# A change to a kernel

A Trainium2 kernel in raw Bass. Each change is traced through the code before it is run; then its result is given, and at the end why.

## The inputs

From the reference program:

~~~python
kernel_name = 'mk_gps_d1_gnn_r8_5b1157'
~~~

The reference program's inputs, by name, type and shape:

~~~text
x: float32 [1250, 768]
src: int32 [40000]
dst: int32 [40000]
edge_type_3: int32 [40000]
L0_gnn_W1: float32 [3, 768, 768]
L0_gnn_q1: float32 [768, 4]
L0_gnn_k1: float32 [768, 4]
L0_gnn_b1: float32 [768]
L0_gnn_W2: float32 [3, 768, 768]
L0_gnn_q2: float32 [768, 1]
L0_gnn_k2: float32 [768, 1]
L0_gnn_b2: float32 [768]
L0_mix_W_qkv: float32 [768, 2304]
L0_mix_b_qkv: float32 [2304]
L0_mix_W_out: float32 [768, 768]
L0_mix_b_out: float32 [768]
L0_ffn_weight_t: int8 [768, 768]
L0_ffn_bias: float32 [768]
~~~

## The kernel

This version passes the check below. Parts that the changes do not touch are left out, as marked.

~~~python
from contextlib import ExitStack
import concourse.bass as bass
from concourse import mybir
F32 = mybir.dt.float32
F16 = mybir.dt.float16
BF16 = mybir.dt.bfloat16
I32 = mybir.dt.int32
I8 = mybir.dt.int8
U16 = mybir.dt.uint16
ALU = mybir.AluOpType
ACT = mybir.ActivationFunctionType
AX = mybir.AxisListType
ds = bass.ds
P = 128
N = 1250
D = 768
E = 40000
R = 3
H = 4
HD = D // H
K6 = D // P
NB = -(-N // P)
NPAD = NB * P
TAIL = N - (NB - 1) * P
WD = 42
WK = WD * R
NW = -(-N // WD)
ND = NW * WD
DB = 3 * WD
NDB = ND // DB
DTAIL = N - (NDB - 1) * DB
ET = 125
NT = E // ET
CW = 384
# ... lines 35 to 37 left out
V2_0 = U2 + 2
EARLY = 5
# ... lines 40 to 45 stand in the diff
WN = 21
NWN = ND // WN
KN = WN * R
QN = NB * KN
QH = QN // 2
NTAB = 64
# ... lines 52 to 60 stand in the diff
MAXG = -(-NT // TG)
AW = P + 2
A_STEP = 4096
MAGIC = 12582912.0
def build(nc, x, src, dst, et, W1, q1, k1, b1, W2, q2, k2, b2, Wqkv, bqkv, Wo, bo, wf, bf, W1t, W2t, out):
    ctx = ExitStack()
    with ctx:
# ... lines 68 to 71 left out
        def keep(name, shape, dt, size):
            n = size
            for s in shape[1:]:
                n *= s
            t = nc.alloc_sbuf_tensor_at(name, shape, dt, offset=used[0])
            used[0] += -(-n // 32) * 32
            return t
        def place(name, shape, dt, offset):
            return nc.alloc_sbuf_tensor_at(name, shape, dt, offset=base + KEEP + -(-offset // 32) * 32)
        ident = keep("ident", [P, P], F32, 4)
        ident16 = keep("ident16", [P, P], F16, 2)
        identb = keep("identb", [P, P], BF16, 2)
# ... lines 84 to 90 stand in the diff
        mv = keep("mv", [P, 2, 2], F32, 4)
        rstd = keep("rstd", [P, 2, 1], F32, 4)
        bq_col = keep("bq_col", [P, K6], F32, 4)
        cst = keep("cst", [P, 4], F32, 4)
# ... lines 95 to 97 left out
        tick = keep("tick", [P, 2], F32, 4)
        ones = keep("ones", [P, P], F32, 4)
        tabrow = keep("tabrow", [1, NTAB], I32, 4)
        wqk_hi = keep("wqk_hi", [P, K6, 2 * R * H], F16, 2)
        wqk_lo = keep("wqk_lo", [P, K6, 2 * R * H], F16, 2)
        wqk2_hi = keep("wqk2_hi", [P, K6, 2 * R], F16, 2)
        wqk2_lo = keep("wqk2_lo", [P, K6, 2 * R], F16, 2)
        codeT = keep("codeT", [P, NTP], F32, 4)
        sloT = keep("sloT", [P, NTP], F32, 4)
        zrow = keep("zrow", [P, QH], F16, 2)
        assert used[0] <= base + KEEP, used
        xt_hi = place("xt_hi", [P, K6, NPAD], F16, 0)
        xt_lo = place("xt_lo", [P, K6, NPAD], F16, 15360)
        wst = [place(f"wst{j}", [P, K6, CW], F32, 30720 + 9216 * j) for j in range(2)]
        w_hi = [place(f"w_hi{j}", [P, K6, CW], F16, 49152 + 4608 * j) for j in range(2)]
        w_lo = [place(f"w_lo{j}", [P, K6, CW], F16, 58368 + 4608 * j) for j in range(2)]
# ... lines 114 to 130 left out
        sel = place("sel", [2 * R * H, H, 2, R, WN], F32, 195840)
        kq = place("kq", [2 * R * H, NPAD], F32, 190720)
# ... lines 133 to 135 left out
        oh_q = place("oh_q", [P, TG, QN], F16, 190720)
        oh_p = place("oh_p", [P, TG, P], F16, 200800)
        cb = [place(f"cb{j}", [P, QN], U16, 185344 + 1280 * j) for j in range(2)]
        cc_ = [place(f"cc{j}", [P, QN], U16, 145408 + 1280 * j) for j in range(2)]
        ev = [place(f"ev{j}", [P, CW], F32, 67584 + 1536 * j) for j in range(2)]
        ev2 = [place(f"ev2_{j}", [P, 2, CW], F16, 67584 + 1536 * j) for j in range(2)]
        hn = [place(f"hn{j}", [P, NDB, CW], F32, 72288 + 15360 * j) for j in range(2)]
        kq2 = place("kq2", [2 * R, NPAD], F32, 82944)
        CT = place("CT", [P, NWN, NB, R, WN], U16, 127008)
        assert 127008 + NWN * QN * 2 <= 202900
# ... lines 146 to 153 stand in the diff
        tmm = place("tmm", [P, 3, 2], F32, 108832)
        tbc = place("tbc", [P, 3, 2, NTAB], F32, 108864)
        srow = place("srow", [NTAB, 2, NT], F32, 110400)
# ... lines 157 to 162 left out
        ltri = place("ltri", [NTAB, NTAB], F32, 118176)
        e_blk = place("e_blk", [P, 3, ET], F32, 118432)
# ... lines 165 to 171 stand in the diff
        mx = place("mx", [32, H, WD], F32, 113376)
        mx2 = place("mx2", [32, H, WD], F32, 114048)
        tq = place("tq", [32, 2, R * H, WD], F32, 114720)
        xrh = [place(f"xrh{j}", [P, R, NB, XH], F32, (72288, 0)[j]) for j in range(2)]
        qbc = [place(f"qbc{j}", [P, 2, ND], F32, 95456 + 10080 * j) for j in range(2)]
        vb = [place(f"vb{j}", [P, ND], F32, 23168 + 5056 * j) for j in range(2)]
# ... lines 178 to 185 left out
        qb2 = [place(f"qb2_{j}", [P, 2, R, GW], F32, 101568 + 6048 * j) for j in range(2)]
        v2 = [place(f"v2_{j}", [P, GW], F32, 113664 + 1024 * j) for j in range(2)]
# ... lines 188 to 211 left out
        ps = ctx.enter_context(nc.psum_tensor("ps", [P, 8, 512], F32))
        ps16 = ps[:, :, :].bitcast(F16)
        psb = ps[:, :, :].bitcast(BF16).rearrange("p b n -> p (b n)")
        def scratch(name, shape, dt):
            return nc.dram_tensor(name, shape, dt, kind="Internal").ap()
# ... lines 217 to 221 left out
        mb_d = scratch("mb_d", (NW, WK, ND), BF16)
# ... lines 223 to 228 left out
        def sub(t, i):
            v = t[:, ds(i, 1)]
            if len(v.shape) == 2:
                return v
            names = "abcd"[:len(v.shape) - 2]
            return v.rearrange(f"p o {' '.join(names)} -> p (o {names[0]}) {' '.join(names[1:])}")
# ... lines 235 to 247 left out
        w_lo_done = sem("w_lo_done")
        g_done = sem("g_done")
        g_free = sem("g_free")
# ... lines 251 to 267 left out
        acc_out = sem("acc_out")
# ... lines 269 to 272 left out
        ev_out = [sem(f"ev_out{j}") for j in range(2)]
        wqk_step = sem("wqk_step")
        kc_done = sem("kc_done")
        kc_free = sem("kc_free")
        kl_done = sem("kl_done")
        kr_done = sem("kr_done")
        kr_out = sem("kr_out")
# ... lines 280 to 288 left out
        sel_done = sem("sel_done")
        kb_mm = sem("kb_mm")
        kb_done = sem("kb_done")
# ... lines 292 to 298 left out
        ct_in = [sem(f"ct_in{j}") for j in range(2)]
        mt_done = sem("mt_done")
        mt_tr = sem("mt_tr")
        mb_done = sem("mb_done")
        mb_out = [sem(f"mb_out{j}") for j in range(2)]
        mk_step = sem("mk_step")
# ... lines 305 to 314 left out
        x_done = sem("x_done")
# ... lines 316 to 354 left out
        def weights_free(eng, c):
            if c < C_Q:
                eng.wait_ge(g_done, NB * (c + 1))
            elif c < C_O:
                eng.wait_ge(q_done, 3 * NRG * (c - C_Q + 1))
# ... lines 360 to 376 stand in the diff
            count = eng.snap((word >> 9) & 127, min_val=1, max_val=MAXG)
            first = eng.snap(word >> 16, min_val=0, max_val=NWN * MAXG)
            return tile0, count, first
# ... lines 380 to 387 left out
        def store_window(sp, w, stage, u):
            sp.wait_ge(ct_ev, w + 2)
            sp.dma_start(ct_d[:, ds(w, 1), :].rearrange("p o n -> p (o n)"), stage[u][:, :]).then_inc(ct_out[u], 16)
# ... lines 391 to 398 stand in the diff
                         ev[j][:, :].rearrange("p (h n) -> p h n", h=2)).then_inc(ev_out[j], 16)
        CH2 = [W2[r, :, c * CW:(c + 1) * CW].rearrange("(k p) n -> p k n", p=P) for r in range(R) for c in range(2)]
        C_Q, C_O, C_X = 4, 6, 8
        C_2 = C_X + 2 * R
        def weights_load(sp, m):
            sp.wait_ge(w_hi_done, C_X + m - 1)
            sp.wait_ge(w_lo_done, C_X + m - 1)
            sp.dma_start(wst[m % 2][:, :, :], CH[C_X + m]).then_inc(w_in[m % 2], 16)
# ... lines 407 to 413 left out
        def store_h(sp, h, parts=(0, 1)):
            for q in parts:
                b0, b1 = PARTS[q]
# ... lines 417 to 442 left out
        def _(sp):
# ... lines 444 to 504 left out
            for i in range(NB):
                for w in block_windows(i):
                    store_window(sp, w, cc_, (w - W_Q) % 2)
# ... lines 508 to 514 stand in the diff
            sp.wait_ge(xb_done, NB + 1)
            sp.wait_ge(ct_out[0], 16 * 36 + 16)
# ... lines 517 to 520 left out
            weights_load(sp, 1)
            for c in range(2):
                with sp.Fori(0, NB // 2) as ii:
                    for j in range(2):
# ... lines 525 to 569 stand in the diff
            for h in range(H):
                if h >= 2:
# ... lines 572 to 591 left out
                sp.dma_start(wst[m][:, :, :], CH2[m]).then_inc(w_in[m], 16)
            for q in range(2):
# ... lines 594 to 600 stand in the diff
                for r in range(R):
                    sp.dma_start(kbc2[u * KN + r * WN:u * KN + (r + 1) * WN, :],
                                 kq2_d[R + r, 0:ND].unsqueeze(0).to_broadcast([WN, ND])).then_inc(k2_in, 16)
            sp.dma_start(qr2[0:NW, :, :], kq2_d[0:R, 0:ND].rearrange("a (w d) -> w a d", d=WD)).then_inc(q2_in, 16)
# ... lines 605 to 656 left out
        def _(pool):
# ... lines 658 to 683 left out
            def w_lo_part(c):
                pool.wait_ge(w_hi_done, c + 1)
                pool.wait_ge(w_lo_done, c)
                if c >= 2:
                    weights_free(pool, c - 2)
                pool.tensor_tensor(w_lo[c % 2][:, :, :], wst[c % 2][:, :, :], w_hi[c % 2][:, :, :], ALU.subtract).then_inc(w_lo_done, 1)
# ... lines 690 to 702 left out
            pool.memset(sel[:, :, :, :, :], 0.0).then_inc(sel_done, 1)
            pool.wait_ge(sel_done, 1)
            for h in range(H):
                for u in range(2):
# ... lines 707 to 714 stand in the diff
                pool.memset(pf[j][:, ND:ND + 4], 0.0).then_inc(one_done, 1)
            pool.wait_ge(mm_done, H * R * NB + 2)
            pool.memset(xt_hi[:, :, ND:NPAD], 0.0)
            pool.memset(xt_lo[:, :, ND:NPAD], 0.0).then_inc(pad_done, 1)
# ... lines 719 to 747 left out
        def _(act):
            def w_hi_part(c):
                act.wait_ge(w_in[c % 2], 16 * (c // 2 + 1))
                if c >= 2:
                    weights_free(act, c - 2)
                act.activation(w_hi[c % 2][:, :, :], wst[c % 2][:, :, :], ACT.Copy).then_inc(w_hi_done, 1)
# ... lines 754 to 809 left out
            for i in range(NB):
                for hf in range(2):
                    act.wait_ge(y_tr, 2 * i + hf + 1)
                    act.activation(yt_hi[:, 3 * hf:3 * hf + 3, i * P:(i + 1) * P], ps[:, 2 + hf, 0:3 * P].rearrange("p (k n) -> p k n", k=3),
                                   ACT.Copy).then_inc(y_hi, 1)
                for w in block_windows(i):
                    late_out(w)
# ... lines 817 to 874 stand in the diff
                    act.wait_ge(hm_step, 2 * h + step // 3 + 1)
                    if h >= 1:
                        act.wait_ge(hf_done, 2 * h)
                    act.activation(he_e[0:DB, b0:b1, :], he_m[0:DB, b0:b1, :], ACT.Relu, scale=-1.0).then_inc(hx_step, 1)
# ... lines 879 to 891 left out
            def pair(i, ss, sums_of=None):
                a, n = i % R * H + i // R, i * NB + 2 * ss
                for j in range(2):
                    act.wait_ge(v_step, n + j + 1)
                    act.activation(tb[j][:, :], qbc[i % 2][:, 1, :], ACT.Exp, bias=sub(kcol_leak, 2 * ss + j)[:, a:a + 1]).then_inc(y_exp, 1)
                if sums_of is not None:
# ... lines 898 to 904 stand in the diff
                    act.wait_ge(qb_in[i % 2], 16 * (i // 2 + 1))
# ... lines 906 to 919 left out
            def ht_hi(hf):
                for k, b in enumerate(BLOCKS):
                    n = hf * NDB + k
                    act.wait_ge(tr_done, 2 * NB + n + 1)
                    act.activation(xt_hi[:, 3 * hf:3 * hf + 3, b * DB:(b + 1) * DB],
                                   ps[:, n % 4, 0:3 * DB].rearrange("p (k n) -> p k n", k=3), ACT.Copy).then_inc(th_done, 1)
            w_hi_part(C_2)
            ht_hi(0)
# ... lines 928 to 938 stand in the diff
                    for j in range(2):
                        n = (2 * R + m) * NB + 2 * ii + j
                        act.wait_ge(ev_out[j], 16 * ((2 * R + m) * NB // 2 + ii) + 16)
                        act.wait_ge(g_done, 6 * NB + n + 1)
                        act.activation(ev2[j][:, 1, :], ps[:, 6 + j, 0:CW], ACT.Copy).then_inc(xr_hi, 1)
# ... lines 944 to 983 left out
        def _(dve):
# ... lines 985 to 1070 left out
            with dve.Fori(0, NB // 2) as ii:
                for j in range(2):
                    row_stats(sub(X, 2 * ii + j), j, 2 * ii + j, mv[:, j, :])
                for j in range(2):
# ... lines 1075 to 1077 left out
                    dve.tensor_scalar(xn[j][:, :], sub(X, i), mv[:, j, 0:1], rstd[:, j, :], ALU.subtract, ALU.mult).then_inc(ln_done, 1)
                for j in range(2):
                    for hf in range(2):
                        lo_half(2 * ii + j, j, hf)
# ... lines 1082 to 1096 stand in the diff
                dve.wait_ge(w_lo_done, c)
                weights_free(dve, c - 2)
                dve.tensor_tensor(w_lo[c % 2][:, :, :], wst[c % 2][:, :, :], w_hi[c % 2][:, :, :], ALU.subtract).then_inc(w_lo_done, 1)
# ... lines 1100 to 1185 left out
            for i in range(NB):
# ... lines 1187 to 1195 left out
                if i >= NB - 2:
                    w_lo_part(C_O + i - (NB - 2))
            dve.wait_ge(wqk_step, 2)
            dve.tensor_tensor(wqk_lo[:, :, :], ps[:, 4, 0:K6 * 2 * R * H].rearrange("p (k n) -> p k n", k=K6), wqk_hi[:, :, :],
# ... lines 1200 to 1210 stand in the diff
                    with dve.Fori(i0, i1) as ii:
                        for j in range(2):
                            i = 2 * ii + j
                            dve.wait_ge(g_done, 4 * NB + c * NB + i + 1)
                            dve.tensor_tensor(sub(X, i)[:, c * CW:(c + 1) * CW], ps[:, 6 + j, 0:CW], sub(X, i)[:, c * CW:(c + 1) * CW],
# ... lines 1216 to 1241 stand in the diff
                dve.wait_ge(q_sem, q_count)
                dve.wait_ge(t_step, t0 + 1)
                qv = qr[0:NW, :, :].rearrange("p (r h) d -> p r h d", r=R)
# ... lines 1245 to 1268 left out
            def head_z(h, q):
                b0, b1 = PARTS[q]
# ... lines 1271 to 1328 left out
            def ht_lo(hf):
                for k, b in enumerate(BLOCKS):
                    n = hf * NDB + k
                    dve.wait_ge(th_done, 2 * NB + n + 1)
                    dve.tensor_tensor(xt_lo[:, 3 * hf:3 * hf + 3, b * DB:(b + 1) * DB],
                                      ps[:, n % 4, 0:3 * DB].rearrange("p (k n) -> p k n", k=3),
                                      xt_hi[:, 3 * hf:3 * hf + 3, b * DB:(b + 1) * DB], ALU.subtract).then_inc(tl_done, 1)
            ht_lo(0)
            for q in range(2):
# ... lines 1338 to 1344 stand in the diff
                    dve.wait_ge(k2_in, 96)
                with dve.Fori(0, NB // 2) as ii:
                    for j in range(2):
                        dve.wait_ge(xr_hi, m * NB + 2 * ii + j + 1)
                        dve.tensor_tensor(ev2[j][:, 0, :], ps[:, 6 + j, 0:CW], ev2[j][:, 1, :], ALU.subtract).then_inc(g_free, 1)
# ... lines 1350 to 1377 left out
            def weights_part(g, r, ss):
                n = U2 + (g * R + r) * NB + 2 * ss
                for j in range(2):
                    s = 2 * ss + j
# ... lines 1382 to 1388 stand in the diff
                    dve.wait_ge(plo_done, n - U2 + j + 1)
                    dve.scalar_tensor_tensor(p2[j][:, :].rearrange("p (w d) -> p w d", d=WN), v2[j][:, :].rearrange("p (w d) -> p w d", d=WN), 2.0,
                                             CT[:, g * GN:(g + 1) * GN, ds(2 * ss + j, 1), r, :].rearrange("p w o d -> p w (o d)"),
# ... lines 1392 to 1439 left out
        def _(pe):
# ... lines 1441 to 1462 left out
            def product(c, t_hi, t_lo, i, bank):
                hi, lo = w_hi[c % 2], w_lo[c % 2]
                for k in range(K6):
                    a_hi, a_lo = t_hi[:, k, ds(i * P, P)], t_lo[:, k, ds(i * P, P)]
                    pe.matmul(ps[:, bank, 0:CW], a_hi, hi[:, k, :], start=(k == 0), stop=False)
                    pe.matmul(ps[:, bank, 0:CW], a_hi, lo[:, k, :], start=False, stop=False)
                    last = pe.matmul(ps[:, bank, 0:CW], a_lo, hi[:, k, :], start=False, stop=(k == K6 - 1))
                return last
# ... lines 1471 to 1577 left out
            def node_columns(hi, lo, n):
                for i in range(NB):
                    o = ps[:, 4, i * n:(i + 1) * n]
                    for k in range(K6):
                        a_hi, a_lo = xt_hi[:, k, i * P:(i + 1) * P], xt_lo[:, k, i * P:(i + 1) * P]
                        pe.matmul(o, a_hi, hi[:, k, :], start=(i == 0 and k == 0), stop=False, skip_group_check=True)
# ... lines 1584 to 1601 stand in the diff
                with pe.Fori(0, NB // 2) as ii:
# ... lines 1603 to 1654 stand in the diff
                out = [ps[:, bank_of(h, b), b % 2 * (HD + 1):(b % 2 + 1) * (HD + 1)] for b in range(NDB)]
                pe.wait_ge(p_done, n + 3)
                for b in range(NDB):
                    if first and h >= 1 and b == PARTS[0][0]:
                        pe.wait_ge(he_done, 2 * h - 1)
                    mm = pe.matmul(out[b], pf[j][:, b * DB:b * DB + P], x, start=(first and b % 2 == 0), stop=False, skip_group_check=True)
# ... lines 1661 to 1672 left out
            for hf in range(2):
                pe.wait_ge(hn_in[hf], 16)
                for i, b in enumerate(BLOCKS):
# ... lines 1676 to 1679 left out
                    for k in range(3):
                        last = pe.transpose(ps[:, n % 4, k * DB:(k + 1) * DB], hn[hf][0:DB, b, k * P:(k + 1) * P], ident[0:DB, 0:DB])
# ... lines 1682 to 1689 stand in the diff
                with pe.Fori(0, NB // 2) as ii:
                    for j in range(2):
                        pe.wait_ge(g_free, 12 * NB + m * NB + 2 * ii + j + 1)
# ... lines 1693 to 1699 stand in the diff
            def unit_products2(g, r, s, j, first):
                rows = x2[r]
                def cols(a, b):
                    return rows[:, ds(s, 1), a:b].rearrange("p o n -> p (o n)")
                for b in range(2):
                    bank = 4 * (g % 2) + 2 * b
                    p_hi, p_lo = ph2[j][:, b * DB:b * DB + P], pl2[j][:, b * DB:b * DB + P]
                    for p, off, n1 in ((p_hi, D, 1), (p_hi, 0, 0), (p_lo, D, 1)):
                        start = first and p is p_hi and n1 == 1
                        pe.matmul(ps[:, bank, 0:CW], p, cols(off, off + CW), start=start, stop=False, skip_group_check=True)
                        mm = pe.matmul(ps[:, bank + 1, 0:CW + n1], p, cols(off + CW, off + D + n1), start=start, stop=False, skip_group_check=True)
# ... lines 1711 to 1731 left out
            def ffn_product(b):
# ... lines 1733 to 1736 left out
                for hf in range(2):
                    for k in range(K6):
                        mm = pe.matmul(ps[0:DB, 4 + 2 * j + hf, 0:CW], fqt[j][:, k, 0:DB], wf16[:, k, hf * CW:(hf + 1) * CW],
# ... lines 1740 to 1755 left out
def kernel(**inputs):
# ... lines 1757 to 1762 left out
    for name in _INS:
# ... lines 1764 to 1768 left out
        args.append(nc.dram_tensor(f"in_{name}", a.shape, _mybir.dt.from_np(a.dtype), kind="ExternalInput").ap())
    for name in ("W1", "W2"):
        a = _np.ascontiguousarray(arrays[f"in_L0_gnn_{name}"].transpose(0, 2, 1))
        arrays[f"in_{name}t"] = a
        args.append(nc.dram_tensor(f"in_{name}t", a.shape, F32, kind="ExternalInput").ap())
# ... lines 1774 to 1777 left out
~~~

## The check

Each version is built for the chip and then run in the instruction-level simulator with its race detector on. The run must end, and the outputs must be finite and agree with the reference within bounds. A version can fail by a data race, a semaphore race, a deadlock, NaN or inf, wrong values, a read of memory that it has not written, or a refusal by the build. The simulator fills memory that was never written with NaN and refuses most reads of bytes that still belong to an earlier tile.

## Change 1, to the kernel above

~~~diff
--- before.py
+++ after.py
@@ -40,6 +40,7 @@
 PARTS = ((4, NDB), (0, 4))
 BLOCKS = [b for b0, b1 in PARTS for b in range(b0, b1)]
 NRG = 4
+ROWS = ((0, 4), (4, 8), (8, NB))
 RG = NPAD // NRG
 BIG = -1e30
 GW = 2 * DB
@@ -52,9 +53,14 @@
 GN = GW // WN
 NG = ND // GW
 M2_0 = 1
-KEEP = 9504
+KEEP = 9984
 WT_TILES = 2 * R * K6
 PW = 25
+PM = 3 * K6
+S0 = 2 * PM
+SW = 32
+S1 = S0 + SW * NW
+LO_AT = (0, 6, 12, 17, 23)
 TG = 7
 PARTS_OF = ((0, 2), (2, 4), (4, 6), (6, 7))
 NTP = NT + 8
@@ -84,7 +90,7 @@
         pat = keep("pat", [P, QN], U16, 2)
         iota_l = keep("iota_l", [P, P], F16, 2)
         neg_w = keep("neg_w", [P, NWN], F32, 4)
-        kcol = keep("kcol", [P, NB, R * H], F32, 4)
+        kcol = keep("kcol", [P, NB, 2 * R * H], F32, 4)
         kcol_leak = keep("kcol_leak", [P, NB, R * H], F32, 4)
         mkt = keep("mkt", [P, H, NW], F32, 4)
         stat = keep("stat", [P, 2, 2, 6], F32, 4)
@@ -146,8 +152,7 @@
         mt = [place(f"mt{j}", [P, NB, WK], BF16, 70656 + 2528 * j) for j in range(2)]
         mb = [place(f"mb{j}", [P, ND], BF16, 86816 + 2560 * j) for j in range(2)]
         kbc = place("kbc", [P, H, ND], F32, 91936)
-        tt_junk = [place(f"tt_junk{j}", [P, ND], BF16, 112096 + 2528 * j) for j in range(H // 2)]
-        mk4 = [place(f"mk4_{j}", [P, H], F32, 122208 + 32 * j) for j in range(2)]
+        tt_junk = [place(f"tt_junk{j}", [P, ND], BF16, 112096 + 2528 * j) for j in range(H)]
         e_int = place("e_int", [P, 3, 3, ET], I32, 98304)
         e_flt = place("e_flt", [P, 3, 3, ET], F32, 102816)
         e_key = place("e_key", [P, 3, ET], F32, 107328)
@@ -165,7 +170,7 @@
         e_code = place("e_code", [P, 3, ET], F32, 119936)
         e_lo = place("e_lo", [P, 3, ET], F32, 121440)
         patf = place("patf", [P, QN], F32, 122944)
-        qr = place("qr", [32, R * H, WD], F32, 119200)
+        qr = place("qr", [32, R * H, WD], F32, 122240)
         mr = place("mr", [32, H, WK], F32, 107328)
         al = place("al", [32, R, H, WD], F32, 109344)
         al2 = place("al2", [32, R, H, WD], F32, 111360)
@@ -360,17 +365,10 @@
             else:
                 eng.wait_ge(g_done, NB * (c - 1))
         CH = chunks()
-        def w1_segments():
-            out, p = [], 0
-            while p < NW // 2:
-                def chunk(w):
-                    return 2 * w // NB if w < PW else None
-                q = p + 1
-                while q < NW // 2 and q not in (1, NW // 2 - 1) and (chunk(2 * q), chunk(2 * q + 1)) == (chunk(2 * p), chunk(2 * p + 1)):
-                    q += 1
-                out.append((p, q, (chunk(2 * p), chunk(2 * p + 1))))
-                p = q
-            return out
+        def products_of(w):
+            return range((S0 + SW * w) // PM, (S0 + SW * (w + 1)) // PM)
+        def mask_bank(w):
+            return 4 if w % 2 else 1
         def window(eng, w):
             word = eng.value_load(tabrow[0:1, ds(w, 1)], min_val=0, max_val=(NWN * MAXG << 16) + (MAXG << 9) + NT)
             tile0 = eng.snap(word & 511, min_val=0, max_val=NT - 1)
@@ -391,8 +389,6 @@
         def load_windows(sp, w0, w1, which):
             sp.dma_start(CT[:, w0:w1, :, :, :].rearrange("p w a r d -> p (w a r d)"),
                          ct_d[:, w0:w1, :].rearrange("p w n -> p (w n)")).then_inc(ct_in[which], 16)
-        def splittable(p1):
-            return min(2 * R, min(4 * p1, 2 * PW) // NB + 2)
         def store_xr(sp, m, i, j):
             r, h0 = m // 2, m % 2 * 2
             sp.dma_start(xr_d[h0:h0 + 2, r, ds(i, 1), :, :].rearrange("h o p n -> p (o h) n"),
@@ -508,7 +504,7 @@
                 for t in block_tiles(i):
                     if t + 3 < WT_TILES:
                         wq_load(t + 3)
-            sp.wait_ge(kr_out, NRG)
+            sp.wait_ge(kr_out, len(ROWS))
             sp.dma_start(kq_d[:, :], kq[:, :]).then_inc(kq_st, 16)
             weights_load(sp, 0)
             sp.wait_ge(y_lo, 2 * NB)
@@ -525,45 +521,43 @@
                         i = 2 * ii + j
                         sp.wait_ge(g_free, 4 * NB + c * NB + i + 3)
                         sp.dma_start(acc_d[ds(i * P, P), c * CW:(c + 1) * CW], sub(X, i)[:, c * CW:(c + 1) * CW]).then_inc(acc_out, 16)
-            sp.wait_ge(kb_mm, 1)
+            sp.wait_ge(g_done, 6 * NB)
             load_windows(sp, 0, 2, 0)
             sp.dma_start(qr[0:NW, :, :], kq_d[0:R * H, 0:ND].rearrange("a (w d) -> w a d", d=WD)).then_inc(qr_in, 16)
             sp.wait_ge(kb_mm, H)
             load_windows(sp, 50, NWN, 1)
-            loaded = 4
-            for m in range(2, loaded):
-                weights_load(sp, m)
-            for p0, p1, chunk in w1_segments():
-                with sp.Fori(p0, p1) as wi:
-                    for jw in range(2):
-                        w = 2 * wi + jw
-                        sp.wait_ge(mb_done, w + 3)
-                        sp.dma_start(mb_d[ds(w, 1), :, :].rearrange("o p n -> (o p) n"), mb[jw][0:WK, :]).then_inc(mb_out[jw], 16)
-                        if chunk[jw] is not None:
-                            for j in range(2):
-                                sp.wait_ge(g_free, 6 * NB + 2 * w + j + 3)
-                                store_xr(sp, chunk[jw], 2 * w + j - NB * chunk[jw], j)
-                for m in range(loaded, min(2 * R, splittable(p1) + 2)):
-                    weights_load(sp, m)
-                loaded = min(2 * R, splittable(p1) + 2)
-            def last_stores(v0, v1):
-                with sp.Fori(v0, v1) as v:
-                    for j in range(2):
-                        sp.wait_ge(g_free, 6 * NB + 2 * v + j + 3)
-                        store_xr(sp, 2 * R - 1, 2 * v + j - NB * (2 * R - 1), j)
-            last_stores(PW, PW + 2)
+            weights_load(sp, 2)
+            def store_mask(w):
+                sp.wait_ge(mb_done, w + 1)
+                sp.dma_start(mb_d[w, :, :], mb[w % 2][0:WK, :]).then_inc(mb_out[w % 2], 16)
+            def store_product(n):
+                sp.wait_ge(g_free, 6 * NB + n + 3)
+                store_xr(sp, n // NB, n % NB, n % 2)
+            store_mask(0)
+            for n in range(2):
+                store_product(n)
+            for w in range(NW):
+                if w >= 1:
+                    store_mask(w)
+                for n in products_of(w):
+                    store_product(n)
+                if w in (2, 8, 14):
+                    weights_load(sp, 3 + w // 6)
+            for n in range(S1 // PM, S1 // PM + 2):
+                store_product(n)
             for j in range(2):
                 sp.wait_ge(ev_out[j], 16 * PW + 16)
-                sp.wait_ge(mb_out[j], 16 * NW // 2 + 16)
-            sp.wait_ge(mk_step, 5 * NW + 10)
-            sp.wait_ge(mt_tr, NW + 2)
+                sp.wait_ge(mb_out[j], 16 * NW // 2)
+            sp.wait_ge(mk_step, H * NW)
+            sp.wait_ge(mt_tr, NW)
             load_head(sp, 0)
             sp.wait_ge(t_step, 14)
             sp.dma_start(tq_d.rearrange("s a (w d) -> w (s a) d", d=WD), tq[0:NW, :, :, :].rearrange("w s a d -> w (s a) d")).then_inc(tq_st, 16)
-            last_stores(PW + 2, PW + 3)
+            store_product(S1 // PM + 2)
             sp.wait_ge(tq_st, 16)
             load_table(sp, 0)
-            last_stores(PW + 3, PW + NB // 2)
+            for n in range(S1 // PM + 3, 2 * R * NB):
+                store_product(n)
             for j in range(2):
                 sp.wait_ge(ev_out[j], 16 * (PW + NB // 2) + 16)
             sp.dma_start(b1_bc[:, :], b1.unsqueeze(0).to_broadcast([P, D])).then_inc(b1_in, 16)
@@ -594,7 +588,7 @@
                 store_h(sp, H - 1, (q,))
                 sp.wait_ge(h_st, 16 * (2 * H - 1 + q))
                 load_h(sp, 1, *PARTS[q], 1 + q)
-            sp.wait_ge(kr_out, 2 * NRG)
+            sp.wait_ge(kr_out, 2 * len(ROWS))
             sp.dma_start(kq2_d[:, :], kq2[:, :]).then_inc(kq2_st, 16)
             sp.wait_ge(kq2_st, 16)
             for u in range(2):
@@ -707,8 +701,6 @@
                     last = pool.affine_select(out=sel[:, h, u, :, :], in_=sel[:, h, u, :, :], compare_op=ALU.not_equal, fill=1.0, base=-(R * H + h),
                                               pattern=[[-H, R], [0, WN]], channel_multiplier=1)
             last.then_inc(sel_done, 1)
-            for m in range(2, 2 * R):
-                w_lo_part(C_X + m)
             pool.wait_ge(g_done, 12 * NB)
             for j in range(2):
                 pool.memset(xrh[j][:, :, :, HD:HD + 1].rearrange("p r b o -> p (r b) o"), 1.0)
@@ -817,58 +809,62 @@
             act.wait_ge(wt_used, WT_TILES)
             act.activation(wqk_hi[:, :, :], ps[:, 4, 0:K6 * 2 * R * H].rearrange("p (k n) -> p k n", k=K6), ACT.Copy).then_inc(wqk_step, 1)
             act.activation(wqk2_hi[:, :, :], ps[:, 5, 0:K6 * 2 * R].rearrange("p (k n) -> p k n", k=K6), ACT.Copy).then_inc(wqk_step, 1)
-            for g in range(NRG):
+            for g, (b0, b1) in enumerate(ROWS):
                 act.wait_ge(kr_done, g + 1)
-                act.activation(kq[:, g * RG:(g + 1) * RG], ps[0:2 * R * H, g, 0:RG], ACT.Copy).then_inc(kr_out, 1)
+                act.activation(kq[:, b0 * P:b1 * P], ps[0:2 * R * H, g, 0:(b1 - b0) * P], ACT.Copy).then_inc(kr_out, 1)
             act.wait_ge(kc_free, 1)
-            act.activation(kcol_leak[:, :, :], kcol[:, :, :], ACT.Copy, scale=0.2).then_inc(kl_done, 1)
+            act.activation(kcol_leak[:, :, :], kcol[:, :, R * H:2 * R * H], ACT.Copy, scale=0.2).then_inc(kl_done, 1)
             act.sem_inc(ev_out[0], 16)
             act.sem_inc(ev_out[1], 16)
-            act.sem_inc(mb_out[0], 16)
-            act.sem_inc(mb_out[1], 16)
-            act.sem_inc(mb_done, 2)
-            act.sem_inc(mt_tr, 2)
             w_hi_part(C_X)
+            def node_values(n):
+                h = H - 1 - n
+                b = 3 - 3 * (n % 2)
+                act.wait_ge(kb_mm, n + 1)
+                act.activation(kbc[0:WK, h, :].rearrange("p (q n) -> p q n", q=3), ps[0:WK, b:b + 3, 0:ND // 3], ACT.Copy).then_inc(kb_done, 1)
+            act.wait_ge(g_done, 6 * NB)
+            node_values(0)
+            node_values(1)
+            act.wait_ge(acc_out, 16 * 2 * NB)
+            act.wait_ge(ct_in[0], 16 * 4)
+            def xr_part(n):
+                act.wait_ge(ev_out[n % 2], 16 * (n // 2) + 16)
+                act.wait_ge(g_done, 6 * NB + n + 1)
+                act.activation(ev[n % 2][:, :], ps[:, 6 + n % 2, 0:CW], ACT.Copy).then_inc(g_free, 1)
+                if n % NB == NB - 1 and n // NB + 2 < 2 * R:
+                    w_hi_part(C_X + n // NB + 2)
+            def mask(w):
+                if w >= 2:
+                    act.wait_ge(mt_tr, w - 1)
+                act.activation(mt[w % 2][:, :, :].rearrange("p a (u k) -> p u a k", u=2),
+                               CT[:, 2 * w:2 * w + 2, :, :, :].rearrange("p u a r d -> p u a (r d)"),
+                               ACT.Relu, bias=cst[:, 3:4], scale=BIG).then_inc(mt_done, 1)
+            def mask_out(w):
+                o = 1024 * mask_bank(w)
+                act.wait_ge(mt_tr, w + 1)
+                if w >= 2:
+                    act.wait_ge(mk_step, H * (w - 1))
+                    act.wait_ge(mb_out[w % 2], 16 * (w // 2))
+                act.activation(mb[w % 2][0:WK, :], psb[0:WK, o:o + ND], ACT.Copy).then_inc(mb_done, 1)
+            mask(0)
+            node_values(2)
+            mask_out(0)
+            mask(1)
+            node_values(3)
+            xr_part(0)
             w_hi_part(C_X + 1)
-            for n, h in enumerate(range(H - 1, -1, -1)):
-                act.wait_ge(kb_mm, n + 1)
-                if n == 2:
-                    act.wait_ge(acc_out, 16 * 2 * NB)
-                act.activation(kbc[0:WK, h, :].rearrange("p (q n) -> p q n", q=3), ps[0:WK, 3 * (n % 2):3 * (n % 2) + 3, 0:ND // 3], ACT.Copy).then_inc(kb_done, 1)
-            act.wait_ge(ct_in[0], 16 * 4)
-            def xr_part(n, k, j):
-                act.wait_ge(ev_out[j], 16 * k + 16)
-                act.wait_ge(g_done, 6 * NB + n + 1)
-                act.activation(ev[j][:, :], ps[:, 6 + j, 0:CW], ACT.Copy).then_inc(g_free, 1)
-            def mask(w, jw):
-                act.wait_ge(mt_tr, w + 1)
-                act.activation(mt[jw][:, :, :].rearrange("p a (u k) -> p u a k", u=2),
-                               CT[:, ds(2 * w, 2), :, :, :].rearrange("p u a r d -> p u a (r d)"),
-                               ACT.Relu, bias=cst[:, 3:4], scale=BIG).then_inc(mt_done, 1)
-            split = 2
-            mask(0, 0)
-            for p0, p1, chunk in w1_segments():
-                if p0 < 12 <= p1:
-                    act.wait_ge(ct_in[1], 16)
-                with act.Fori(p0, p1) as wi:
-                    for jw in range(2):
-                        w = 2 * wi + jw
-                        after = p1 < NW // 2 or jw == 0
-                        act.wait_ge(mt_tr, w + 3)
-                        act.wait_ge(mk_step, 5 * w + 5)
-                        act.wait_ge(mb_out[jw], 16 * wi + 16)
-                        act.activation(mb[jw][0:WK, :], psb[0:WK, 1024 * (4 - 2 * jw):1024 * (4 - 2 * jw) + ND], ACT.Copy).then_inc(mb_done, 1)
-                        if after:
-                            mask(w + 1, 1 - jw)
-                        if chunk[jw] is not None:
-                            for j in range(2):
-                                xr_part(2 * w + j, w, j)
-                for m in range(split, splittable(p1)):
-                    w_hi_part(C_X + m)
-                split = splittable(p1)
-            with act.Fori(PW, PW + NB // 2) as v:
-                for j in range(2):
-                    xr_part(2 * v + j, v, j)
+            xr_part(1)
+            for w in range(NW):
+                if w >= 1:
+                    mask_out(w)
+                    if w == 20:
+                        act.wait_ge(ct_in[1], 16)
+                    if w + 1 < NW:
+                        mask(w + 1)
+                for n in products_of(w):
+                    xr_part(n)
+            for n in range(S1 // PM, 2 * R * NB):
+                xr_part(n)
             def head_tail(h, step):
                 b0, b1 = PARTS[step // 3]
                 if step % 3 == 0:
@@ -898,7 +894,7 @@
                     head_sums(sums_of)
                 for j in range(2):
                     act.wait_ge(p_done, n + j + 1)
-                    act.activation(vb[j][:, :], qbc[i % 2][:, 0, :], ACT.Exp, bias=sub(kcol, 2 * ss + j)[:, a:a + 1]).then_inc(x_done, 1)
+                    act.activation(vb[j][:, :], qbc[i % 2][:, 0, :], ACT.Exp, bias=sub(kcol, 2 * ss + j)[:, R * H + a:R * H + a + 1]).then_inc(x_done, 1)
             for h in range(H):
                 for r in range(R):
                     i = h * R + r
@@ -928,11 +924,11 @@
             for step in range(6):
                 head_tail(H - 1, step)
             ht_hi(1)
-            for g in range(NRG):
-                act.wait_ge(kr_done, NRG + g + 1)
-                act.activation(kq2[:, g * RG:(g + 1) * RG], ps[0:2 * R, g, 0:RG], ACT.Copy).then_inc(kr_out, 1)
+            for g, (b0, b1) in enumerate(ROWS):
+                act.wait_ge(kr_done, len(ROWS) + g + 1)
+                act.activation(kq2[:, b0 * P:b1 * P], ps[0:2 * R, g, 0:(b1 - b0) * P], ACT.Copy).then_inc(kr_out, 1)
             act.wait_ge(kc_free, 2)
-            act.activation(kcol_leak[:, :, 0:R], kcol[:, :, 0:R], ACT.Copy, scale=0.2).then_inc(kl_done, 1)
+            act.activation(kcol_leak[:, :, 0:R], kcol[:, :, R:2 * R], ACT.Copy, scale=0.2).then_inc(kl_done, 1)
             w_hi_part(C_2 + 1)
             for m in range(2 * R):
                 with act.Fori(0, NB // 2) as ii:
@@ -1082,15 +1078,17 @@
             for i in range(len(PARTS_OF)):
                 dve.sem_inc(oh_free[i], 1)
             def one_hots(w, tile0, count, first):
+                neg = neg_w[0:ET, ds(w, 1)]
                 with dve.Fori(0, count) as jj:
                     n1 = dve.snap(first + jj + 1)
-                    t0 = nc.s_assert_within(tile0 + TG * jj, 0, NTP - TG, skip_runtime_bounds_check_because="tile0 + TG * count <= NT + TG - 1 for every window of the table")
+                    t0 = dve.snap(nc.s_assert_within(tile0 + TG * jj, 0, NTP - TG, skip_runtime_bounds_check_because="tile0 + TG * count <= NT + TG - 1 for every window of the table"))
+                    codes, slots = codeT[0:ET, ds(t0, TG)], sloT[0:ET, ds(t0, TG)]
                     for i, (u0, u1) in enumerate(PARTS_OF):
                         dve.wait_ge(oh_free[i], n1)
                         for u in range(u0, u1):
-                            dve.tensor_scalar(oh_q[0:ET, u, :], pat[0:ET, :], codeT[0:ET, ds(t0 + u, 1)], neg_w[0:ET, ds(w, 1)],
+                            dve.tensor_scalar(oh_q[0:ET, u, :], pat[0:ET, :], codes[:, u:u + 1], neg,
                                               ALU.subtract, ALU.is_equal)
-                            last = dve.tensor_scalar(oh_p[0:ET, u, :], iota_l[0:ET, :], sloT[0:ET, ds(t0 + u, 1)], None, ALU.is_equal)
+                            last = dve.tensor_scalar(oh_p[0:ET, u, :], iota_l[0:ET, :], slots[:, u:u + 1], None, ALU.is_equal)
                         last.then_inc(oh_rdy[i], 1)
             def w_lo_part(c):
                 dve.wait_ge(w_hi_done, c + 1)
@@ -1200,11 +1198,11 @@
                               ALU.subtract).then_inc(wqk_step, 1)
             dve.tensor_tensor(wqk2_lo[:, :, :], ps[:, 5, 0:K6 * 2 * R].rearrange("p (k n) -> p k n", k=K6), wqk2_hi[:, :, :],
                               ALU.subtract).then_inc(wqk_step, 1)
+            dve.wait_ge(kc_done, 1)
+            dve.tensor_copy(kcol[:, :, :], ps[:, 4, 0:NB * 2 * R * H].rearrange("p (i n) -> p i n", i=NB)).then_inc(kc_free, 1)
             dve.wait_ge(xb_done, 1)
             for i in range(NB):
                 dve.tensor_tensor(X[:, i, :], X[:, i, :], bsum[:, :], ALU.add).then_inc(xb_done, 1)
-            dve.wait_ge(kc_done, 1)
-            dve.tensor_copy(kcol[:, :, :], ps[:, 4, 0:NB * 2 * R * H].rearrange("p (i n) -> p i n", i=NB)[:, :, R * H:2 * R * H]).then_inc(kc_free, 1)
             dve.wait_ge(xb_done, NB + 1)
             for c in range(2):
                 for i0, i1 in ((0, 1), (1, NB // 2)):
@@ -1216,26 +1214,19 @@
                                               ALU.add).then_inc(g_free, 1)
                     if c == 1 and i0 == 0:
                         w_lo_part(C_X)
-            w_lo_part(C_X + 1)
-            dve.sem_inc(mk_step, 10)
-            dve.wait_ge(kb_done, H)
-            def maxima(w, jw):
-                dve.wait_ge(mb_done, w + 3)
-                dve.wait_ge(mk_step, 5 * w + 10)
-                for h in range(H):
-                    if h % 2 == 0:
-                        if h:
-                            dve.wait_ge(mk_step, 5 * w + 10 + h)
-                        dve.memset(tick[:, jw:jw + 1], 0.0)
-                    dve.tensor_tensor_reduce(out=tt_junk[h % 2][0:WK, :], in0=kbc[0:WK, h, :], in1=mb[jw][0:WK, :], scale=1.0, scalar=2 * BIG,
-                                             op0=ALU.subtract, op1=ALU.max, accum_out=mk4[jw][0:WK, h:h + 1]).then_inc(mk_step, 1)
-            def keep_maxima(w, jw):
-                dve.wait_ge(mk_step, 5 * w + 14)
-                dve.tensor_copy(mkt[0:WK, :, ds(w, 1)].rearrange("p h o -> p (h o)"), mk4[jw][0:WK, :]).then_inc(mk_step, 1)
-            with dve.Fori(0, NW // 2) as wi:
-                for jw in range(2):
-                    maxima(2 * wi + jw, jw)
-                    keep_maxima(2 * wi + jw, jw)
+            for w in range(NW):
+                dve.wait_ge(mb_done, w + 1)
+                for k, h in enumerate(range(H - 1, -1, -1)):
+                    if k % 2 == 0:
+                        if w >= 1:
+                            dve.wait_ge(mk_step, H * w + k - 2)
+                        dve.memset(tick[:, k // 2:k // 2 + 1], 0.0)
+                    if w == 0:
+                        dve.wait_ge(kb_done, k + 1)
+                    dve.tensor_tensor_reduce(out=tt_junk[k][0:WK, :], in0=kbc[0:WK, h, :], in1=mb[w % 2][0:WK, :], scale=1.0, scalar=2 * BIG,
+                                             op0=ALU.subtract, op1=ALU.max, accum_out=mkt[0:WK, h, w:w + 1]).then_inc(mk_step, 1)
+                if w in LO_AT:
+                    w_lo_part(C_X + 1 + LO_AT.index(w))
             def softmax_tables(t0, nh, tr_count, q_sem, q_count, mr, qr, al, al2, mx, mx2, tq):
                 dve.wait_ge(t_tr, tr_count)
                 dve.tensor_copy(mr[0:NW, :, :], ps[0:NW, 0, 0:nh * WK].rearrange("p (h k) -> p h k", h=nh)).then_inc(t_step, 1)
@@ -1338,7 +1329,7 @@
                 head_out(H - 1, q, *PARTS[q])
             ht_lo(1)
             dve.wait_ge(kc_done, 2)
-            dve.tensor_copy(kcol[:, :, 0:R], ps[:, 4, 0:NB * 2 * R].rearrange("p (i n) -> p i n", i=NB)[:, :, R:2 * R]).then_inc(kc_free, 1)
+            dve.tensor_copy(kcol[:, :, 0:2 * R], ps[:, 4, 0:NB * 2 * R].rearrange("p (i n) -> p i n", i=NB)).then_inc(kc_free, 1)
             dve.sem_inc(mk2_step, 4)
             for m in range(2 * R):
                 if m == M2_0:
@@ -1382,7 +1373,7 @@
                     dve.wait_ge(p_done, n + j + 1)
                     dve.tensor_scalar(v2[j][:, :], qb2[g % 2][:, 1, r, :], sub(kcol_leak, s)[:, r:r + 1], None, ALU.add).then_inc(v_step, 1)
                     dve.wait_ge(v_step, V2_0 + 2 * (n - U2 + j) + 1)
-                    dve.scalar_tensor_tensor(v2[j][:, :], qb2[g % 2][:, 0, r, :], sub(kcol, s)[:, r:r + 1], v2[j][:, :],
+                    dve.scalar_tensor_tensor(v2[j][:, :], qb2[g % 2][:, 0, r, :], sub(kcol, s)[:, R + r:R + r + 1], v2[j][:, :],
                                              ALU.add, ALU.max).then_inc(v_step, 1)
                 for j in range(2):
                     dve.wait_ge(x_done, n + j + 1)
@@ -1584,18 +1575,23 @@
                         pe.matmul(o, a_hi, lo[:, k, :], start=False, stop=False, skip_group_check=True)
                         last = pe.matmul(o, a_lo, hi[:, k, :], start=False, stop=(k == K6 - 1), skip_group_check=True)
                 last.then_inc(kc_done, 1)
-            def node_rows(hi, lo, n):
-                for g in range(NRG):
-                    for k in range(K6):
-                        for step, (w, t) in enumerate(((hi, xt_hi), (hi, xt_lo), (lo, xt_hi))):
-                            last = pe.matmul(ps[0:n, g, 0:RG], w[:, k, :], t[:, k, g * RG:(g + 1) * RG], start=(k == 0 and step == 0),
-                                             stop=(k == K6 - 1 and step == 2))
+            def node_rows(n, layer):
+                pe.wait_ge(kc_free, layer)
+                for g, (b0, b1) in enumerate(ROWS):
+                    for i in range(b0, b1):
+                        last = pe.transpose(ps[0:n, g, (i - b0) * P:(i - b0 + 1) * P], kcol[:, i, 0:n], ident[:, :])
                     last.then_inc(kr_done, 1)
             pe.wait_ge(wqk_step, 4)
             node_columns(wqk_hi, wqk_lo, 2 * R * H)
             pe.wait_ge(y_lo, 2 * NB)
-            node_rows(wqk_hi, wqk_lo, 2 * R * H)
+            node_rows(2 * R * H, 1)
             pe.wait_ge(ct_ev, NWN + 1)
+            def node_values(n):
+                h = H - 1 - n
+                for q in range(3):
+                    last = pe.matmul(ps[0:WK, 3 - 3 * (n % 2) + q, 0:ND // 3], sel[:, h, :, :, :].rearrange("p u r d -> p (u r d)"),
+                                     kq[:, q * ND // 3:(q + 1) * ND // 3], start=True, stop=True)
+                last.then_inc(kb_mm, 1)
             for c in range(2):
                 cc = C_O + c
                 pe.wait_ge(w_lo_done, cc + 1)
@@ -1603,52 +1599,55 @@
                     for j in range(2):
                         pe.wait_ge(g_free, 4 * NB + c * NB + 2 * ii + j + 1)
                         product(cc, yt_hi, yt_lo, 2 * ii + j, 6 + j).then_inc(g_done, 1)
-            def mask_rows(w, jw):
+                if c == 0:
+                    pe.wait_ge(kc_free, 1)
+                    pe.wait_ge(kr_out, len(ROWS))
+                    pe.wait_ge(sel_done, 2)
+                    node_values(0)
+                    node_values(1)
+            def mask_rows(w):
                 pe.wait_ge(mt_done, w + 1)
-                pe.wait_ge(mb_done, w + 1)
+                if w >= 2:
+                    pe.wait_ge(mb_done, w - 1)
                 for a in range(NB):
                     n = min(P, ND - a * P)
-                    o = 1024 * (4 - 2 * jw) + a * P
-                    last = pe.transpose(psb[0:WK, o:o + n], mt[jw][0:n, a, :], identb[0:n, 0:n])
+                    o = 1024 * mask_bank(w) + a * P
+                    last = pe.transpose(psb[0:WK, o:o + n], mt[w % 2][0:n, a, :], identb[0:n, 0:n])
                 last.then_inc(mt_tr, 1)
-            pe.wait_ge(kc_free, 1)
-            pe.wait_ge(kr_out, NRG)
-            pe.wait_ge(sel_done, 2)
-            for n, h in enumerate(range(H - 1, -1, -1)):
-                if n >= 2:
-                    pe.wait_ge(kb_done, n - 1)
-                for q in range(3):
-                    last = pe.matmul(ps[0:WK, 3 * (n % 2) + q, 0:ND // 3], sel[:, h, :, :, :].rearrange("p u r d -> p (u r d)"),
-                                     kq[:, q * ND // 3:(q + 1) * ND // 3], start=True, stop=True)
-                last.then_inc(kb_mm, 1)
-            pe.wait_ge(kb_done, H)
-            mask_rows(0, 0)
-            for p0, p1, chunk in w1_segments():
-                for c in chunk:
-                    if c is not None:
-                        pe.wait_ge(w_lo_done, C_X + c + 1)
-                with pe.Fori(p0, p1) as wi:
-                    for jw in range(2):
-                        w = 2 * wi + jw
-                        after = p1 < NW // 2 or jw == 0
-                        if chunk[jw] is not None:
-                            for j in range(2):
-                                pe.wait_ge(g_free, 6 * NB + 2 * w + j + 1)
-                                product(C_X + chunk[jw], xt_hi, xt_lo, 2 * w + j - NB * chunk[jw], 6 + j).then_inc(g_done, 1)
-                        if after:
-                            mask_rows(w + 1, 1 - jw)
-            def last_products(v0, v1):
-                with pe.Fori(v0, v1) as v:
-                    for j in range(2):
-                        pe.wait_ge(g_free, 6 * NB + 2 * v + j + 1)
-                        product(C_X + 2 * R - 1, xt_hi, xt_lo, 2 * v + j - NB * (2 * R - 1), 6 + j).then_inc(g_done, 1)
-            pe.wait_ge(w_lo_done, C_X + 2 * R)
-            last_products(PW, PW + 2)
-            pe.wait_ge(mk_step, 5 * NW + 10)
+            def product_steps(q0, q1):
+                for q in range(q0, q1):
+                    n, k, step = q // PM, q % PM // 3, q % 3
+                    c, i = C_X + n // NB, n % NB
+                    if q % PM == 0:
+                        if i == 0:
+                            pe.wait_ge(w_lo_done, c + 1)
+                        pe.wait_ge(g_free, 6 * NB + n + 1)
+                    w = w_lo[c % 2] if step == 1 else w_hi[c % 2]
+                    a = xt_lo if step == 2 else xt_hi
+                    mm = pe.matmul(ps[:, 6 + n % 2, 0:CW], a[:, k, i * P:(i + 1) * P], w[:, k, :], start=(q % PM == 0), stop=(q % PM == PM - 1))
+                    if q % PM == PM - 1:
+                        mm.then_inc(g_done, 1)
+            product_steps(0, PM)
+            pe.wait_ge(kb_done, 1)
+            node_values(2)
+            pe.wait_ge(kb_done, 2)
+            mask_rows(0)
+            product_steps(PM, PM + PM // 2)
+            pe.wait_ge(mb_done, 1)
+            node_values(3)
+            product_steps(PM + PM // 2, S0)
+            for w in range(NW):
+                product_steps(S0 + SW * w, S0 + SW * (w + 1))
+                if w < 2:
+                    pe.wait_ge(kb_done, w + 3)
+                if w + 1 < NW:
+                    mask_rows(w + 1)
+            product_steps(S1, S1 + 2 * PM)
+            pe.wait_ge(mk_step, H * NW)
             for h in range(H):
                 last = pe.transpose(ps[0:NW, 0, h * WK:(h + 1) * WK], mkt[0:WK, h, :], ident[0:WK, 0:WK])
             last.then_inc(t_tr, 1)
-            last_products(PW + 2, PW + NB // 2)
+            product_steps(S1 + 2 * PM, 2 * R * NB * PM)
             pe.wait_ge(one_done, 2)
             def unit_products(n, h, r, s, j, first):
                 x = xrh[h % 2][:, r, :, :][:, ds(s, 1), :].rearrange("p o n -> p (o n)")
@@ -1682,8 +1681,8 @@
                     last.then_inc(tr_done, 1)
             pe.wait_ge(tl_done, 4 * NB + 4)
             pe.wait_ge(pad_done, 1)
-            node_rows(wqk2_hi, wqk2_lo, 2 * R)
             node_columns(wqk2_hi, wqk2_lo, 2 * R)
+            node_rows(2 * R, 2)
             for m in range(2 * R):
                 cc = C_2 + m
                 pe.wait_ge(w_lo_done, cc + 1)
@@ -1693,7 +1692,7 @@
                         product(cc, xt_hi, xt_lo, 2 * ii + j, 6 + j).then_inc(g_done, 1)
                 if m == 2 * R - 2:
                     pe.wait_ge(mk2_step, 2 * NW + 4)
-                    pe.wait_ge(kr_out, 2 * NRG)
+                    pe.wait_ge(kr_out, 2 * len(ROWS))
                     pe.transpose(ps[0:NW, 0, 0:WK], mkt[0:WK, 0, :], ident[0:WK, 0:WK]).then_inc(t_tr, 1)
             pe.wait_ge(one_done, 4)
             pe.wait_ge(t_step, 16)
~~~

### Trace

1. Hunks in order.
- Constants: ROWS has three groups, KEEP is 9984, PM=18, S0=36, SW=32, S1=996.
- kcol doubles to [P,10,24]. mk4 goes, tt_junk becomes four, qr moves to 122240.
- w1_segments and splittable give way to products_of and mask_bank.
- sp: kr_out count 3, unrolled mask and product stores, new waits on g_done, mk_step, mt_tr and mb_out.
- Pool: the w_lo_part loop for m=2..5 goes.
- act: kq from three banks, node_values, xr_part, mask and mask_out, without the seed increments of mb_out, mb_done and mt_tr.
- dve: snapped t0, full kcol copy, maxima straight into mkt, w_lo_part at LO_AT.
- pe: node_rows by transposing kcol, product_steps interleaved with masks, layer 2 columns before rows.

2. Space. kcol grows 10*12*4=480 bytes, and KEEP grows 9984-9504=480. CT ends at 127008+75600=202608; plus 9984 gives 212592. The Trainium skill's SBUF page puts the usable space at about 208 KiB, so a few hundred bytes remain if base excludes only the scratch. The four tt_junk end at 119680+2520=122200, and qr is 122240..124256, below CT. No printed clash; some placements are left out.

3. kcol and node_rows. `dve.tensor_copy(kcol[:, :, :], ...)` waits kc_done 1 and increments kc_free; pe waits `kc_free, layer` before transposing. Each [128,24] input gives [24,128] fp32; four fill 512 columns of one bank, and group 2 has two. Columns 0:12 and 12:24 keep their meaning: `R * H + a` in vb and `[R*H:2*R*H]` in kcol_leak. In layer 2, R+r and `R:2 * R` agree. Columns first in layer 2 uses bank 4 behind the same tl_done and pad_done waits, and rows need only banks 0..2. kr_out thresholds 3 and 6 match three increments a layer.

4. node_values banks. n=0 writes 3..5, n=1 writes 0..2, after kc_free 1 (bank 4 read) and kr_out 3 (banks 0..2 read). n=2 waits kb_done 1, reusing 3..5. mask_rows(0) writes banks 1 and 2 after kb_done 2. n=3 waits mb_done 1 before reusing 0..2. mask_rows(1) in banks 4,5 waits kb_done 3, and mask_rows(2) waits kb_done 4 with mb_done 1. No conflict. h=1 and h=0 of kbc still follow `act.wait_ge(acc_out, 16 * 2 * NB)`.

5. Can g_free be met by the wrong engine? n=1 needs 6*NB+2. act's first xr_part increment comes after acc_out 320, which needs every sp store, the last of which waits g_free 6*NB+2. All dve increments therefore precede it.

6. First trips. act: mask(0), node_values(2), mask_out(0), mask(1), node_values(3), xr_part(0). pe: product 0, node 2, mask_rows(0), half of product 1, mb_done 1, node 3, rest of product 1. Each wait has an earlier producer. At w=1, steps 68..99 complete products 3 and 4; starting product 5 needs xr_part(3), which act reaches after mask_out(1) and mask(2), neither needing mask_rows(2). At w=15, steps 516..547, product 30 begins at 540 and needs w_lo chunk C_X+3, made by dve at w=12. At w=29, steps 964..995 finish 53 and 54. No cycle.

7. Weights. Loads 3, 4 and 5 follow sp w=2, 8, 14; they need lo of C_X+1, C_X+2, C_X+3 from dve w=0, 6, 12. act converts C_X+2..C_X+5 after products 9, 19, 29, 39, at w=4, 10, 15, 21; dve subtracts at 6, 12, 17, 23. All precede the consuming products.

8. Maxima. At (w, k=0) dve waits mk_step 4w-2, so tt_junk[0] and [1] of w-1 and the tick[0] memset ahead of them are finished. At k=2 it waits 4w. act refills mb[w%2] after mk_step 4(w-1), which covers w-2, and mb_out 16*(w//2), which counts exactly the earlier stores of that parity. CT windows 50 and up are awaited at w=20, ahead of their first use in mask(25).

9. one_hots: codes and slots take TG columns at t0, and the bound NTP-TG still covers them. The operand values are the same.

10. The tail. sp issues store_mask(29), products 53 and 54, then 55 and 56, and only then waits `mb_out[j], 16 * NW // 2`=240. Who else waits for the last two mask stores? act's mask_out(28) and (29) wait only 224, the stores of 26 and 27.

11. Who next writes those bytes? Pool: `pool.wait_ge(g_done, 12 * NB)` followed directly by the memset of `xrh[j][:, :, :, HD:HD + 1]`. xrh[0] starts at 72288. The neighbouring placements (vb at 23168, qbc at 95456) suggest XH=193, so column HD lies at 72288+772k+768. k=22 gives 90040, inside mb[1] (89376..91896); mb[0] is hit likewise.

12. Does g_done 120 imply those stores are complete? Product 59 needs g_free from xr_part(57), which needs ev_out[1] 16*28+16=464: the seed plus 28 odd stores, the last being store 55. Before the change, store 55 stood in last_stores(PW+2, PW+3), after the mb_out wait, so the chain carried that completion. Now store 55 is issued before it, and pe's own `mk_step, H * NW` covers only dve's reads. Pool's memset thus has no semaphore path from the reads of mb by store_mask(28) and (29).

13. Does the queue close it? The DMA page says completion is not FIFO per issuing engine, though on one queue of one engine a later completion shows that earlier reads are done. Mask rows of 126 would use 14 engines and store 55 sixteen, so the reads are physically likely over; the order rests on that alone, not on an mb_out wait.

14. Remaining tail: t_tr transposes use bank 0, 504 columns, after kb_done 4. load_head still follows ev_out 416 (products through 49), mb_out 240, mk_step 120 and mt_tr 30. Both sound.

15. Weighing: banks, counts and weight order hold. The one weak place is Pool's memset of xrh[0] over mb, whose old ordering went with the early store of product 55. If the detector demands a semaphore path, a data race between the mask store DMA and the memset is reported; if it credits same-queue read order, the version may pass. The forecast is a data race, with real uncertainty.

Verdict before the run: it fails with a data race (chance of passing: 50 in 100).

### Result

The version passed the check.

## Why change 1 passed

A near version failed with a data race:

~~~text
RaceCondition: Single-core race (core 0)
WRITE(w_lo0_82) without proper synchronization with prior op READ(w_lo0_82) which is PE instruction #4265, but this WRITE is only synchronized with PE instructions through #4215.
Prior Instruction I-16345 :  PE Matmult out=[dt.float32@ps_set+3584:[[4096, 128], [1, 384]]] in=[dt.float16@w_lo0_82_set:[[2304, 128], [1, 384]], dt.float16@xt_hi_76_set+640:[[7680, 128], [1, 128]]] start_tensor_calc=False stop_tensor_calc=False tile_size=(128, 128) tile_position=(0, 0) 
[cut]
~~~

From that version to this one:

~~~diff
--- before.py
+++ after.py
@@ -61,4 +61,5 @@
 SW = 32
 S1 = S0 + SW * NW
+LO_AT = (0, 6, 12, 17, 23)
 TG = 7
 PARTS_OF = ((0, 2), (2, 4), (4, 6), (6, 7))
@@ -1078,13 +1079,15 @@
                 dve.sem_inc(oh_free[i], 1)
             def one_hots(w, tile0, count, first):
+                neg = neg_w[0:ET, ds(w, 1)]
                 with dve.Fori(0, count) as jj:
                     n1 = dve.snap(first + jj + 1)
-                    t0 = nc.s_assert_within(tile0 + TG * jj, 0, NTP - TG, skip_runtime_bounds_check_because="tile0 + TG * count <= NT + TG - 1 for every window of the table")
+                    t0 = dve.snap(nc.s_assert_within(tile0 + TG * jj, 0, NTP - TG, skip_runtime_bounds_check_because="tile0 + TG * count <= NT + TG - 1 for every window of the table"))
+                    codes, slots = codeT[0:ET, ds(t0, TG)], sloT[0:ET, ds(t0, TG)]
                     for i, (u0, u1) in enumerate(PARTS_OF):
                         dve.wait_ge(oh_free[i], n1)
                         for u in range(u0, u1):
-                            dve.tensor_scalar(oh_q[0:ET, u, :], pat[0:ET, :], codeT[0:ET, ds(t0 + u, 1)], neg_w[0:ET, ds(w, 1)],
+                            dve.tensor_scalar(oh_q[0:ET, u, :], pat[0:ET, :], codes[:, u:u + 1], neg,
                                               ALU.subtract, ALU.is_equal)
-                            last = dve.tensor_scalar(oh_p[0:ET, u, :], iota_l[0:ET, :], sloT[0:ET, ds(t0 + u, 1)], None, ALU.is_equal)
+                            last = dve.tensor_scalar(oh_p[0:ET, u, :], iota_l[0:ET, :], slots[:, u:u + 1], None, ALU.is_equal)
                         last.then_inc(oh_rdy[i], 1)
             def w_lo_part(c):
@@ -1223,6 +1226,6 @@
                     dve.tensor_tensor_reduce(out=tt_junk[k][0:WK, :], in0=kbc[0:WK, h, :], in1=mb[w % 2][0:WK, :], scale=1.0, scalar=2 * BIG,
                                              op0=ALU.subtract, op1=ALU.max, accum_out=mkt[0:WK, h, w:w + 1]).then_inc(mk_step, 1)
-                if w in (0, 6, 12, 17, 23):
-                    w_lo_part(C_X + 1 + w // 6 + (w == 17))
+                if w in LO_AT:
+                    w_lo_part(C_X + 1 + LO_AT.index(w))
             def softmax_tables(t0, nh, tr_count, q_sem, q_count, mr, qr, al, al2, mx, mx2, tq):
                 dve.wait_ge(t_tr, tr_count)
~~~

The place most easily broken is the split of weight chunks 1 to 5 over the mask windows on the Vector engine. `LO_AT.index(w)` maps w = 0, 6, 12, 17, 23 to offsets 0 to 4, so `w_lo_part` runs once each for C_X+1 to C_X+5. The call at w=23 is for C_X+5 = 13 and writes `w_lo[1]`, after `weights_free(dve, c - 2)` has waited `g_done` 100, meaning every product of C_X+3, the last reader of that buffer.

The near version's `w // 6 + (w == 17)` gives 0, 1, 2, 3 and, at w=23, 3 again. C_X+4 = 12 is then subtracted twice. The second write goes to `w_lo[0]` behind a wait of only 90, while the chunk's own products still read it.

The message agrees: PE instruction #4265 reads `w_lo0_82` at k=0, and its `xt_hi` offset 640 is row block 5. With PSUM offset 3584 (bank 7) it is likely product 45, the sixth of C_X+4. The write is synchronized only through #4215. The rule, from the message and the code: a buffer's writer must be ordered after its last reader. `weights_free` gives that only if each chunk is passed once. That C_X+5 would also have lacked its low part is not run.

On a chip. No chip run of this version is shown, and a pass in the simulator leaves that open.

The trace in hindsight. Steps 12, 13 and 15 went wrong. Step 12 says "Pool's memset thus has no semaphore path"; step 13 calls the reads "physically likely over". Step 13 does give the DMA page's rule, that within one queue of one SDMA engine a later descriptor's completion guarantees that an earlier one has finished reading; its fault is to weaken that guarantee to likely.

`store_mask(28)` and `store_mask(29)` are issued by sp before `store_product(55)`. By the page's rule for k, 126 rows use the lowest 14 engines and 128 rows use all 16. `ev_out[1]` at 464 therefore shows the reads of `mb` finished, and step 12's own chain carries that through `xr_part(57)` and product 59 to `g_done` 120. The hazard is only a later write over a read, so this suffices. That the checker credits the same order is likely, since it passed; it printed nothing on the pair.

Step 7 reached the right chunk order but closed without quoting `LO_AT.index(w)` or `weights_free`, the lines that decide it.

To carry over. When a loop over chunks is unrolled into hand-picked trips, evaluate the index at every trip and check that each chunk comes up once and that its free-wait covers the buffer written. For a write over bytes that a DMA reads, use the DMA page's same-queue rule on read completion before calling the pair unordered.
